# Fourth image's first convolution moved into the start-up, set-up DMAs moved to other queues, and the Winograd part order, residual prefetch and projection placement rearranged

A Trainium2 kernel in Tile, reviewed for correctness before it was run.

## The reference

~~~python
import numpy as np
import jax
import jax.numpy as jnp
def _softmax(x, axis=-1):
    return jax.nn.softmax(x, axis=axis)
def _gelu(x):
    return jax.nn.gelu(x, approximate=True)
def _silu(x):
    return jax.nn.silu(x)
def _sigmoid(x):
    return jax.nn.sigmoid(x)
def _layernorm(x, axis=-1, eps=1e-5):
    m = jnp.mean(x, axis=axis, keepdims=True)
    v = jnp.var(x, axis=axis, keepdims=True)
    return (x - m) / jnp.sqrt(v + eps)
def _scatter_add(tgt, idx, src, axis=0):
    return tgt.at[idx].add(src)
def _segment_sum(src, seg, n):
    return jax.ops.segment_sum(src, seg, n)
kernel_name = 'mk_conv_seq_d2_conv_nchw1024_16bafa'
def setup_inputs(seed: int = 0):
    np.random.seed(seed)
    _w = jnp.asarray
    def _rec_inputs():
        import jax
        import jax.numpy as jnp
        _gk = jax.random.key(seed)
        x = -0.0003929 + 0.9999 * jax.random.normal(jax.random.fold_in(_gk, 1), (16, 1024, 32, 32), jnp.float32)
        return x
    x = _rec_inputs()
    def _L0_conv_setup():
        import jax, jax.numpy as jnp
        import numpy as np
        B, CIN, H, W = (16, 1024, 32, 32)
        WIDTH = 256
        OUT = 1024
        HEADS = WIDTH // 8
        KS = 3
        def unfold3x3(x):
            xp = jnp.pad(x, ((0, 0), (0, 0), (1, 1), (1, 1)))
            h, w = (x.shape[2], x.shape[3])
            patches = [xp[:, :, i:i + h, j:j + w] for i in range(KS) for j in range(KS)]
            return jnp.stack(patches, axis=2)
        def bn(x, s, b):
            return x * s[None, :, None, None] + b[None, :, None, None]
        def conv1x1(x, w):
            return jnp.einsum('bchw,oc->bohw', x, w)
        def self_att(x, wq, bnq_s, bnq_b, wk, bnk_s, bnk_b, wv, bnv_s, bnv_b, pos_h, pos_w, bnatt_s, bnatt_b):
            b, c, h, w = x.shape
            d = c // HEADS
            q = jax.nn.relu(bn(conv1x1(x, wq), bnq_s, bnq_b))
            k = jax.nn.relu(bn(conv1x1(x, wk), bnk_s, bnk_b))
            v = bn(conv1x1(x, wv), bnv_s, bnv_b)
            unfold_k = unfold3x3(k)
            pos = (pos_h + pos_w).reshape(1, c, KS * KS, 1, 1)
            kp = (unfold_k + pos).reshape(b, HEADS, d, KS * KS, h, w)
            qh = q.reshape(b, HEADS, d, h, w)
            attn = jnp.einsum('bgdhw,bgdkhw->bgkhw', qh, kp)
            attn = jax.nn.softmax(attn, axis=2)
            v_unf = unfold3x3(v).reshape(b, HEADS, d, KS * KS, h, w)
            out = jnp.einsum('bgdkhw,bgkhw->bgdhw', v_unf, attn).reshape(b, c, h, w)
            return jax.nn.relu(bn(out, bnatt_s, bnatt_b))
        key = jax.random.key(seed)
        ks = jax.random.split(key, 16)
        f = lambda k, shp, scale: jax.random.normal(k, shp, dtype=jnp.float32) * scale
        inp = {'x': f(ks[0], (B, CIN, H, W), 1.0), 'w_conv1': f(ks[1], (WIDTH, CIN), 1.0 / np.sqrt(CIN)), 'bn1_s': jnp.ones((WIDTH,), jnp.float32), 'bn1_b': jnp.zeros((WIDTH,), jnp.float32), 'wq': f(ks[2], (WIDTH, WIDTH), 1.0 / np.sqrt(WIDTH)), 'bnq_s': jnp.ones((WIDTH,), jnp.float32), 'bnq_b': jnp.zeros((WIDTH,), jnp.float32), 'wk': f(ks[3], (WIDTH, WIDTH), 1.0 / np.sqrt(WIDTH)), 'bnk_s': jnp.ones((WIDTH,), jnp.float32), 'bnk_b': jnp.zeros((WIDTH,), jnp.float32), 'wv': f(ks[4], (WIDTH, WIDTH), 1.0 / np.sqrt(WIDTH)), 'bnv_s': jnp.ones((WIDTH,), jnp.float32), 'bnv_b': jnp.zeros((WIDTH,), jnp.float32), 'pos_h': f(ks[5], (WIDTH, KS, 1), 1.0), 'pos_w': f(ks[6], (WIDTH, 1, KS), 1.0), 'bnatt_s': jnp.ones((WIDTH,), jnp.float32), 'bnatt_b': jnp.zeros((WIDTH,), jnp.float32), 'w_conv3': f(ks[7], (OUT, WIDTH), 1.0 / np.sqrt(WIDTH)), 'bn3_s': jnp.ones((OUT,), jnp.float32), 'bn3_b': jnp.zeros((OUT,), jnp.float32)}
        return inp
    _L0_conv_all = _L0_conv_setup()
    _L0_conv_in = {k: v for k, v in _L0_conv_all.items() if k in ('w_conv1', 'bn1_s', 'bn1_b', 'wq', 'bnq_s', 'bnq_b', 'wk', 'bnk_s', 'bnk_b', 'wv', 'bnv_s', 'bnv_b', 'pos_h', 'pos_w', 'bnatt_s', 'bnatt_b', 'w_conv3', 'bn3_s', 'bn3_b', )}
    del _L0_conv_all
    def _L1_conv_setup():
        import jax, jax.numpy as jnp
        import numpy as np
        EPS = 1e-05
        def _conv(x, w, stride=1, padding=0):
            return jax.lax.conv_general_dilated(x, w, window_strides=(stride, stride), padding=((padding, padding), (padding, padding)), dimension_numbers=('NCHW', 'OIHW', 'NCHW'))
        def _bn(x, gamma, beta, mean, var):
            inv = gamma / jnp.sqrt(var + EPS)
            return x * inv[None, :, None, None] + (beta - mean * inv)[None, :, None, None]
        key = jax.random.key(seed)
        ks = jax.random.split(key, 16)
        B, Cin, H, W = (64, 1024, 28, 28)
        width, Cout = (256, 1024)
        d = {}
        d['x'] = jax.random.normal(ks[0], (B, Cin, H, W), jnp.float32)
        d['w1'] = jax.random.normal(ks[1], (width, Cin, 1, 1), jnp.float32) * 0.03
        d['w2'] = jax.random.normal(ks[2], (width, width, 3, 3), jnp.float32) * 0.02
        d['w3'] = jax.random.normal(ks[3], (Cout, width, 1, 1), jnp.float32) * 0.03
        for i, c in [(1, width), (2, width), (3, Cout)]:
            d[f'g{i}'] = jnp.ones((c,), jnp.float32)
            d[f'b{i}'] = jnp.zeros((c,), jnp.float32)
            d[f'm{i}'] = jax.random.normal(ks[4 + i], (c,), jnp.float32) * 0.1
            d[f'v{i}'] = jax.random.uniform(ks[8 + i], (c,), jnp.float32, 0.5, 1.5)
        return d
    _L1_conv_all = _L1_conv_setup()
    _L1_conv_in = {k: v for k, v in _L1_conv_all.items() if k in ('w1', 'w2', 'w3', 'g1', 'b1', 'm1', 'v1', 'g2', 'b2', 'm2', 'v2', 'g3', 'b3', 'm3', 'v3', )}
    del _L1_conv_all
    return {
        "x": x,
        "L0_conv_w_conv1": _L0_conv_in["w_conv1"],
        "L0_conv_bn1_s": _L0_conv_in["bn1_s"],
        "L0_conv_bn1_b": _L0_conv_in["bn1_b"],
        "L0_conv_wq": _L0_conv_in["wq"],
        "L0_conv_bnq_s": _L0_conv_in["bnq_s"],
        "L0_conv_bnq_b": _L0_conv_in["bnq_b"],
        "L0_conv_wk": _L0_conv_in["wk"],
        "L0_conv_bnk_s": _L0_conv_in["bnk_s"],
        "L0_conv_bnk_b": _L0_conv_in["bnk_b"],
        "L0_conv_wv": _L0_conv_in["wv"],
        "L0_conv_bnv_s": _L0_conv_in["bnv_s"],
        "L0_conv_bnv_b": _L0_conv_in["bnv_b"],
        "L0_conv_pos_h": _L0_conv_in["pos_h"],
        "L0_conv_pos_w": _L0_conv_in["pos_w"],
        "L0_conv_bnatt_s": _L0_conv_in["bnatt_s"],
        "L0_conv_bnatt_b": _L0_conv_in["bnatt_b"],
        "L0_conv_w_conv3": _L0_conv_in["w_conv3"],
        "L0_conv_bn3_s": _L0_conv_in["bn3_s"],
        "L0_conv_bn3_b": _L0_conv_in["bn3_b"],
        "L1_conv_w1": _L1_conv_in["w1"],
        "L1_conv_w2": _L1_conv_in["w2"],
        "L1_conv_w3": _L1_conv_in["w3"],
        "L1_conv_g1": _L1_conv_in["g1"],
        "L1_conv_b1": _L1_conv_in["b1"],
        "L1_conv_m1": _L1_conv_in["m1"],
        "L1_conv_v1": _L1_conv_in["v1"],
        "L1_conv_g2": _L1_conv_in["g2"],
        "L1_conv_b2": _L1_conv_in["b2"],
        "L1_conv_m2": _L1_conv_in["m2"],
        "L1_conv_v2": _L1_conv_in["v2"],
        "L1_conv_g3": _L1_conv_in["g3"],
        "L1_conv_b3": _L1_conv_in["b3"],
        "L1_conv_m3": _L1_conv_in["m3"],
        "L1_conv_v3": _L1_conv_in["v3"],
    }
def reference(x, L0_conv_w_conv1, L0_conv_bn1_s, L0_conv_bn1_b, L0_conv_wq, L0_conv_bnq_s, L0_conv_bnq_b, L0_conv_wk, L0_conv_bnk_s, L0_conv_bnk_b, L0_conv_wv, L0_conv_bnv_s, L0_conv_bnv_b, L0_conv_pos_h, L0_conv_pos_w, L0_conv_bnatt_s, L0_conv_bnatt_b, L0_conv_w_conv3, L0_conv_bn3_s, L0_conv_bn3_b, L1_conv_w1, L1_conv_w2, L1_conv_w3, L1_conv_g1, L1_conv_b1, L1_conv_m1, L1_conv_v1, L1_conv_g2, L1_conv_b2, L1_conv_m2, L1_conv_v2, L1_conv_g3, L1_conv_b3, L1_conv_m3, L1_conv_v3):
    import jax
    import jax.numpy as jnp
    def _L0_conv_ref(x, w_conv1, bn1_s, bn1_b, wq, bnq_s, bnq_b, wk, bnk_s, bnk_b, wv, bnv_s, bnv_b, pos_h, pos_w, bnatt_s, bnatt_b, w_conv3, bn3_s, bn3_b):
        import jax, jax.numpy as jnp
        import numpy as np
        B, CIN, H, W = (16, 1024, 32, 32)
        WIDTH = 256
        OUT = 1024
        HEADS = WIDTH // 8
        KS = 3
        def unfold3x3(x):
            xp = jnp.pad(x, ((0, 0), (0, 0), (1, 1), (1, 1)))
            h, w = (x.shape[2], x.shape[3])
            patches = [xp[:, :, i:i + h, j:j + w] for i in range(KS) for j in range(KS)]
            return jnp.stack(patches, axis=2)
        def bn(x, s, b):
            return x * s[None, :, None, None] + b[None, :, None, None]
        def conv1x1(x, w):
            return jnp.einsum('bchw,oc->bohw', x, w)
        def self_att(x, wq, bnq_s, bnq_b, wk, bnk_s, bnk_b, wv, bnv_s, bnv_b, pos_h, pos_w, bnatt_s, bnatt_b):
            b, c, h, w = x.shape
            d = c // HEADS
            q = jax.nn.relu(bn(conv1x1(x, wq), bnq_s, bnq_b))
            k = jax.nn.relu(bn(conv1x1(x, wk), bnk_s, bnk_b))
            v = bn(conv1x1(x, wv), bnv_s, bnv_b)
            unfold_k = unfold3x3(k)
            pos = (pos_h + pos_w).reshape(1, c, KS * KS, 1, 1)
            kp = (unfold_k + pos).reshape(b, HEADS, d, KS * KS, h, w)
            qh = q.reshape(b, HEADS, d, h, w)
            attn = jnp.einsum('bgdhw,bgdkhw->bgkhw', qh, kp)
            attn = jax.nn.softmax(attn, axis=2)
            v_unf = unfold3x3(v).reshape(b, HEADS, d, KS * KS, h, w)
            out = jnp.einsum('bgdkhw,bgkhw->bgdhw', v_unf, attn).reshape(b, c, h, w)
            return jax.nn.relu(bn(out, bnatt_s, bnatt_b))
        residual = x
        h = jax.nn.relu(bn(conv1x1(x, w_conv1), bn1_s, bn1_b))
        h = self_att(h, wq, bnq_s, bnq_b, wk, bnk_s, bnk_b, wv, bnv_s, bnv_b, pos_h, pos_w, bnatt_s, bnatt_b)
        h = bn(conv1x1(h, w_conv3), bn3_s, bn3_b)
        return jax.nn.relu(h + residual)
    def _L1_conv_ref(x, w1, w2, w3, g1, b1, m1, v1, g2, b2, m2, v2, g3, b3, m3, v3):
        import jax, jax.numpy as jnp
        import numpy as np
        EPS = 1e-05
        def _conv(x, w, stride=1, padding=0):
            return jax.lax.conv_general_dilated(x, w, window_strides=(stride, stride), padding=((padding, padding), (padding, padding)), dimension_numbers=('NCHW', 'OIHW', 'NCHW'))
        def _bn(x, gamma, beta, mean, var):
            inv = gamma / jnp.sqrt(var + EPS)
            return x * inv[None, :, None, None] + (beta - mean * inv)[None, :, None, None]
        out = jax.nn.relu(_bn(_conv(x, w1), g1, b1, m1, v1))
        out = jax.nn.relu(_bn(_conv(out, w2, stride=1, padding=1), g2, b2, m2, v2))
        out = _bn(_conv(out, w3), g3, b3, m3, v3)
        return jax.nn.relu(out + x)
    def _gn(v, G=32, eps=1e-5):
        B_, C_, H_, W_ = v.shape
        g = v.reshape(B_, G, C_ // G, H_, W_)
        m = jnp.mean(g, axis=(2, 3, 4), keepdims=True)
        s = jnp.var(g, axis=(2, 3, 4), keepdims=True)
        return ((g - m) / jnp.sqrt(s + eps)).reshape(v.shape)
    def _ln_c(v, eps=1e-6):
        m = jnp.mean(v, axis=1, keepdims=True)
        s = jnp.var(v, axis=1, keepdims=True)
        return (v - m) / jnp.sqrt(s + eps)
    def _ln_t(v, eps=1e-5):
        m = jnp.mean(v, axis=-1, keepdims=True)
        s = jnp.var(v, axis=-1, keepdims=True)
        return (v - m) / jnp.sqrt(s + eps)
    def _to_tokens(v):
        B_, C_, H_, W_ = v.shape
        return v.reshape(B_, C_, H_ * W_).transpose(0, 2, 1)
    def _from_tokens(t, like):
        B_, C_, H_, W_ = like.shape
        return t.transpose(0, 2, 1).reshape(B_, C_, H_, W_)
    x = _L0_conv_ref(x, L0_conv_w_conv1, L0_conv_bn1_s, L0_conv_bn1_b, L0_conv_wq, L0_conv_bnq_s, L0_conv_bnq_b, L0_conv_wk, L0_conv_bnk_s, L0_conv_bnk_b, L0_conv_wv, L0_conv_bnv_s, L0_conv_bnv_b, L0_conv_pos_h, L0_conv_pos_w, L0_conv_bnatt_s, L0_conv_bnatt_b, L0_conv_w_conv3, L0_conv_bn3_s, L0_conv_bn3_b)
    x = _L1_conv_ref(x, L1_conv_w1, L1_conv_w2, L1_conv_w3, L1_conv_g1, L1_conv_b1, L1_conv_m1, L1_conv_v1, L1_conv_g2, L1_conv_b2, L1_conv_m2, L1_conv_v2, L1_conv_g3, L1_conv_b3, L1_conv_m3, L1_conv_v3)
    return x
~~~

## The kernel before

This version passed the check below.

~~~python
from contextlib import ExitStack
import concourse.bass as bass
import concourse.tile as tile
from concourse import mybir
from concourse._compat import with_exitstack
from concourse.ap import AP
F32 = mybir.dt.float32
AF = mybir.ActivationFunctionType
ALU = mybir.AluOpType
AX = mybir.AxisListType
P = 128
B, C, H, W = 16, 1024, 32, 32
HW = H * W
WID = 256
NC = C // P
NW = WID // P
HALF = HW // 2
HROWS = H // 2
KK = 9
HEAD_DIM = 8
EPS = 1e-5
RELU = AF.Relu
XSTREAM = 4
NJ = 4
JROWS = H // NJ
JPIX = JROWS * W
PW = W + 2
HALO = (JROWS + 2) * PW
NPOS = 4
G = P // HEAD_DIM
NH = NW * G
NU = 4
NT = H // 2
TILES = NT * NT
_PARAMS = [
    ("L0_conv_bn1_s", NW), ("L0_conv_bn1_b", NW),
    ("L0_conv_bnq_s", NW), ("L0_conv_bnq_b", NW),
    ("L0_conv_bnk_s", NW), ("L0_conv_bnk_b", NW),
    ("L0_conv_bnv_s", NW), ("L0_conv_bnv_b", NW),
    ("L0_conv_bnatt_s", NW), ("L0_conv_bnatt_b", NW),
    ("L0_conv_bn3_s", NC), ("L0_conv_bn3_b", NC),
    ("L1_conv_g1", NW), ("L1_conv_g2", NW), ("L1_conv_g3", NC),
    ("L1_conv_b1", NW), ("L1_conv_b2", NW), ("L1_conv_b3", NC),
    ("L1_conv_m1", NW), ("L1_conv_m2", NW), ("L1_conv_m3", NC),
    ("L1_conv_v1", NW), ("L1_conv_v2", NW), ("L1_conv_v3", NC),
    ("L0_conv_pos_h", 3 * NW), ("L0_conv_pos_w", 3 * NW),
]
_COL = {}
_NPAR = 0
for _n, _k in _PARAMS:
    _COL[_n] = _NPAR
    _NPAR += _k
_NBN = NW + NW + NC
@with_exitstack
def sa_bottleneck_kernel(ctx: ExitStack, tc: tile.TileContext, x, w1t, wqkvt, w3t, u1t, u2t, u3t, params, out):
    nc = tc.nc
    ctx.enter_context(tc.manual_schedule())
    const = ctx.enter_context(tc.tile_pool(name="const", bufs=1))
    wpool = ctx.enter_context(tc.tile_pool(name="wpool", bufs=3))
    xpool = ctx.enter_context(tc.tile_pool(name="xpool", bufs=XSTREAM))
    rpool = ctx.enter_context(tc.tile_pool(name="rpool", bufs=NC))
    hpool = ctx.enter_context(tc.tile_pool(name="hpool", bufs=3))
    apool = ctx.enter_context(tc.tile_pool(name="apool", bufs=1))
    ppool = ctx.enter_context(tc.tile_pool(name="ppool", bufs=4))
    zpool = ctx.enter_context(tc.tile_pool(name="zpool", bufs=1))
    psum = ctx.enter_context(tc.tile_pool(name="psum", bufs=4, space=bass.MemoryType.PSUM))
    dram = ctx.enter_context(tc.tile_pool(name="dram", bufs=1, space=bass.MemoryType.DRAM))
    xs, xr = {}, {}
    def load_x(b, c):
        if b < B:
            t = xpool.tile([P, HW], F32, tag="x", name=f"x_{b}_{c}")
            nc.gpsimd.dma_start(t, x[b, c * P : (c + 1) * P, :])
            xs[b, c] = t
    def load_residual(b, c):
        if b < B:
            t = rpool.tile([P, HW], F32, tag="r", name=f"r_{b}_{c}")
            nc.gpsimd.dma_start(t, x[b, c * P : (c + 1) * P, :])
            xr[b, c] = t
    par = const.tile([P, _NPAR], F32, tag="par", name="par")
    nc.scalar.dma_start(par, params)
    uw = dram.tile([NU, P, NW, NU, WID], F32, tag="uw", name="uw")
    ws = dram.tile([2, P, NW, C], F32, tag="ws", name="ws")
    queue, ready = [], []
    def fetch(name, b):
        t = wpool.tile([P, 2048], F32, tag="w", name=f"{name}_{b}")
        if name[0] == "U":
            i = int(name[1])
            nc.sync.dma_start(t, uw[i].rearrange("p m j o -> p (m j o)"))
            ready.append((name, b, t.rearrange("p (m j o) -> p m j o", m=NW, j=NU)))
            return
        if name in ("w3", "u3"):
            nc.sync.dma_start(t, ws[name == "u3"].rearrange("p n o -> p (n o)"))
            ready.append((name, b, t.rearrange("p (n o) -> p n o", n=NW)))
            return
        src, n = {"w1": (w1t, WID), "wqkv": (wqkvt, 3 * WID), "u1": (u1t, WID)}[name]
        chunks = src.shape[0] // P
        view = t[:, : chunks * n].rearrange("p (c n) -> p c n", n=n)
        nc.sync.dma_start(view, src.rearrange("(c p) n -> p c n", p=P))
        ready.append((name, b, view))
    def more_weights():
        if queue:
            fetch(*queue.pop(0))
    def take(name, b):
        at, of, t = ready.pop(0)
        assert (at, of) == (name, b), (at, of, name, b)
        return t
    def col(name, j, n=1):
        return par[:, _COL[name] + j : _COL[name] + j + n]
    def bn_block(name):
        return par[:, _COL[name] : _COL[name] + _NBN]
    bn_inv = const.tile([P, _NBN], F32, tag="bn_inv", name="bn_inv")
    bn_sh = const.tile([P, _NBN], F32, tag="bn_sh", name="bn_sh")
    bn_a = const.tile([P, _NBN], F32, tag="bn_a", name="bn_a")
    bn_r = const.tile([P, _NBN], F32, tag="bn_r", name="bn_r")
    bn_t = const.tile([P, _NBN], F32, tag="bn_t", name="bn_t")
    nc.vector.tensor_scalar(bn_a, bn_block("L1_conv_v1"), EPS, None, ALU.add)
    nc.scalar.activation(bn_r, bn_a, AF.Sqrt)
    nc.vector.reciprocal(bn_t, bn_r)
    nc.vector.tensor_mul(bn_t, bn_t, bn_a)
    nc.vector.tensor_add(bn_t, bn_t, bn_r)
    nc.vector.tensor_scalar(bn_t, bn_t, 0.5, None, ALU.mult)
    nc.vector.reciprocal(bn_r, bn_t)
    nc.vector.tensor_mul(bn_inv, bn_r, bn_block("L1_conv_g1"))
    nc.vector.tensor_mul(bn_t, bn_inv, bn_block("L1_conv_m1"))
    nc.vector.tensor_sub(bn_sh, bn_block("L1_conv_b1"), bn_t)
    members = const.tile([P, G], F32, tag="members", name="members")
    nc.gpsimd.memset(members, 1.0)
    for base, sign in ((0, 1), (HEAD_DIM - 1, -1)):
        nc.gpsimd.affine_select(
            out=members,
            in_=members,
            compare_op=ALU.is_ge,
            fill=0.0,
            base=base,
            pattern=[[-sign * HEAD_DIM, G]],
            channel_multiplier=sign,
        )
    offsets = const.tile([P, NW, NPOS], F32, tag="offsets", name="offsets")
    pos = const.tile([P, NW, G, NPOS], F32, tag="pos", name="pos")
    for n in range(NW):
        for half, name in enumerate(("L0_conv_pos_h", "L0_conv_pos_w")):
            nc.vector.tensor_tensor(
                offsets[:, n, 2 * half : 2 * half + 2],
                col(name, 3 * n, 2),
                col(name, 3 * n + 2).to_broadcast([P, 2]),
                ALU.subtract,
            )
        nc.vector.tensor_tensor(
            pos[:, n],
            members.unsqueeze(2).to_broadcast([P, G, NPOS]),
            offsets[:, n].unsqueeze(1).to_broadcast([P, G, NPOS]),
            ALU.mult,
        )
    ones = const.tile([P, P], F32, tag="ones", name="ones")
    nc.gpsimd.memset(ones, 1.0)
    eye = const.tile([P, P], F32, tag="eye", name="eye")
    nc.gpsimd.affine_select(
        out=eye, in_=ones, compare_op=ALU.is_equal, fill=0.0, base=0, pattern=[[-1, P]], channel_multiplier=1
    )
    def scaled_weights(which, src, scale):
        t = ppool.tile([P, NW, C], F32, tag="t", name="scaled")
        nc.scalar.dma_start(t, src.rearrange("(n p) o -> p n o", p=P))
        diag = ppool.tile([P, 2 * HW], F32, tag="t", name="diag")[:, :C]
        nc.vector.tensor_tensor(
            diag.rearrange("p (o m) -> p o m", m=P),
            eye.unsqueeze(1).to_broadcast([P, NC, P]),
            scale.unsqueeze(2).to_broadcast([P, NC, P]),
            ALU.mult,
        )
        row = psum.tile([P, C], F32, tag="ps", name="row")
        for half in range(2):
            nc.tensor.matmul(row[:, halves(half)], ones, diag[:, halves(half)], start=True, stop=True)
        for n in range(NW):
            nc.vector.tensor_tensor(t[:, n, :], t[:, n, :], row, ALU.mult)
        nc.scalar.dma_start(ws[which], t)
    def spread(g, dst, shape):
        s = rpool.tile([P, HW], F32, tag="r", name="s")[:, :shape]
        t = rpool.tile([P, HW], F32, tag="r", name="t")[:, :shape]
        nc.vector.tensor_add(s, g(0), g(2))
        nc.vector.tensor_scalar(t, g(1), 0.5, None, ALU.mult)
        nc.vector.scalar_tensor_tensor(dst(1), s, 0.5, t, ALU.mult, ALU.add)
        nc.vector.scalar_tensor_tensor(dst(2), s, 0.5, t, ALU.mult, ALU.subtract)
    def winograd_weights():
        for m in range(NW):
            g = []
            for i in range(3):
                t = rpool.tile([P, HW], F32, tag="r", name="g")[:, : 3 * WID]
                nc.scalar.dma_start(t, u2t[m * P : (m + 1) * P, i * 3 * WID : (i + 1) * 3 * WID])
                g.append(t)
            mid = [rpool.tile([P, HW], F32, tag="r", name="mid")[:, : 3 * WID] for _ in range(2)]
            spread(lambda i: g[i], lambda i: mid[i - 1], 3 * WID)
            for i, row in enumerate((g[0], mid[0], mid[1], g[2])):
                u = ppool.tile([P, 2 * HW], F32, tag="t", name="u")[:, : NU * WID]
                u = u.rearrange("p (j o) -> p j o", j=NU)
                row = row.rearrange("p (j o) -> p j o", j=3)
                spread(lambda j: row[:, j, :], lambda j: u[:, j, :], WID)
                nc.scalar.activation(u[:, 0, :], row[:, 0, :], AF.Identity)
                nc.scalar.activation(u[:, 3, :], row[:, 2, :], AF.Identity)
                nc.scalar.dma_start(uw[i][:, m], u)
            yield
    pads = []
    for name in ("kp", "vh"):
        t = const.tile([P, NW, H + 2, PW], F32, tag=name, name=name)
        nc.gpsimd.memset(t, 0.0)
        pads.append(t)
    kp, vh = pads
    def inside(t, n):
        return t[:, n, 1 : 1 + H, 1 : 1 + W]
    def rows(ap):
        return ap.rearrange("p (r w) -> p r w", w=W)
    def halves(half):
        return slice(half * HALF, (half + 1) * HALF)
    def reduce_conv(chunk, wt, evict):
        ps = [psum.tile([P, HW], F32, tag="ps", name="ps") for _ in range(NW)]
        for c in range(NC):
            src = chunk(c)
            for n in range(NW):
                for half in range(2):
                    nc.tensor.matmul(
                        ps[n][:, halves(half)],
                        wt[:, c, n * P : (n + 1) * P],
                        src[:, halves(half)],
                        start=(c == 0),
                        stop=(c == NC - 1),
                    )
            if c == NC - 1:
                for n in range(NW):
                    evict(n, ps[n])
                more_weights()
            yield c
    class Expand:
        def __init__(self, b, shift):
            self.b, self.shift, self.ahead = b, shift, []
        def seed(self):
            ps = psum.tile([P, HW], F32, tag="ps", name="ps")
            nc.scalar.activation(ps, xr[self.b, len(self.ahead)], AF.Identity)
            self.ahead.append(ps)
        def chunks(self, wt, src, then):
            for o in range(NC):
                ps = self.ahead[o]
                for half in range(2):
                    for n in range(NW):
                        nc.tensor.matmul(
                            ps[:, halves(half)],
                            wt[:, n, o * P : (o + 1) * P],
                            src[:, n, halves(half)],
                            start=False,
                            stop=(n == NW - 1),
                            skip_group_check=True,
                        )
                (self.seed if o + 2 < NC else then)()
                nc.scalar.activation(xr[self.b, o], ps, RELU, bias=self.shift(o), scale=1.0)
                if o == NC - 1:
                    more_weights()
                yield o
    def nothing():
        pass
    def first_conv(b):
        w1 = take("w1", b)
        h = hpool.tile([P, NW, HW], F32, tag="h", name=f"h_{b}")
        def evict(n, ps):
            nc.scalar.activation(
                h[:, n, :], ps, RELU, bias=col("L0_conv_bn1_b", n), scale=col("L0_conv_bn1_s", n)
            )
        hidden[b] = h
        for c in reduce_conv(lambda c: xs.pop((b, c)), w1, evict):
            c += XSTREAM
            load_x(b + c // NC, c % NC)
            yield c - XSTREAM
    hidden, projected, attended = {}, {}, {}
    def by_quarter(name, width, per):
        t = dram.tile([NJ, NW, P * per // HEAD_DIM, width], F32, tag=name, name=name)
        return t.rearrange("j n c w -> n c j w"), t.rearrange("j n (g d) w -> (j n g) (d w)", d=per)
    def project(b):
        wqkv = take("wqkv", b)
        h = hidden.pop(b)
        def conv(which, n):
            ps = psum.tile([P, HW], F32, tag="ps", name="ps")
            at = which * WID + n * P
            for half in range(2):
                for m in range(NW):
                    nc.tensor.matmul(
                        ps[:, halves(half)],
                        wqkv[:, m, at : at + P],
                        h[:, m, halves(half)],
                        start=(m == 0),
                        stop=(m == NW - 1),
                    )
            return ps
        def norm(dst, src, name, n, func):
            nc.scalar.activation(
                dst, src, func,
                bias=col(f"L0_conv_{name}_b", n), scale=col(f"L0_conv_{name}_s", n),
            )
        def halo(name, which, func, pad):
            t = apool.tile([P, HEAD_DIM, HALO], F32, tag=name, name=f"{name}_{b}")
            moved[name] = t.rearrange("p d (r w) -> p d r w", w=PW)
            room, back = by_quarter(name, HALO, HEAD_DIM)
            for n in range(NW):
                norm(inside(pad, n), rows(conv(which, n)), name, n, func)
                block = pad[:, n]
                nc.sync.dma_start(
                    room[n], AP(block.tensor, block.offset, [block.ap[0], [JROWS * PW, NJ], [1, HALO]])
                )
                if n == NW - 1:
                    nc.gpsimd.dma_start(t.rearrange("p d w -> p (d w)"), back)
                yield name, n
        moved = projected[b] = {}
        yield from halo("bnk", 1, RELU, kp)
        q = ppool.tile([P, NW, HW], F32, tag="t", name=f"q_{b}")
        moved["q"] = apool.tile([P, HEAD_DIM, JPIX], F32, tag="qc", name=f"qc_{b}")
        room, back = by_quarter("q", JPIX, HEAD_DIM)
        for n in range(NW):
            norm(q[:, n, :], conv(0, n), "bnq", n, RELU)
            nc.sync.dma_start(room[n], q[:, n, :].rearrange("p (j w) -> p j w", j=NJ))
            if n == NW - 1:
                nc.gpsimd.dma_start(moved["q"].rearrange("p d w -> p (d w)"), back)
            yield "q", n
        for at in halo("bnv", 2, AF.Identity, vh):
            if at[1] == 0:
                ps = psum.tile([P, HW], F32, tag="ps", name="ps")
                for half in range(2):
                    for n in range(NW):
                        nc.tensor.matmul(
                            ps[n * G * NPOS : (n + 1) * G * NPOS, halves(half)],
                            pos[:, n].rearrange("p g t -> p (g t)"),
                            q[:, n, halves(half)],
                            start=True,
                            stop=True,
                        )
                by_offset = ppool.tile([P, 2 * HW], F32, tag="t", name="by_offset")[:, :HW]
                nc.scalar.activation(by_offset, ps, AF.Identity)
                pc = apool.tile([P, NPOS, JPIX], F32, tag="pc", name=f"pc_{b}")
                room, back = by_quarter("pos", JPIX, NPOS)
                by_offset = by_offset.rearrange("p (j w) -> p j w", j=NJ)
                for n in range(NW):
                    nc.sync.dma_start(room[n], by_offset[n * G * NPOS : (n + 1) * G * NPOS])
                nc.gpsimd.dma_start(pc.rearrange("p t w -> p (t w)"), back)
                moved["pos"] = pc
            else:
                more_weights()
            yield at
    def by_row(t):
        return t.rearrange("p d (r w) -> p d r w", w=W)
    def logits(b):
        qc, kc, pc = (projected[b][name] for name in ("q", "bnk", "pos"))
        e = apool.tile([P, KK, JPIX], F32, tag="e", name=f"e_{b}")
        for k in range(KK):
            i, j = divmod(k, 3)
            t = ppool.tile([P, HEAD_DIM, JPIX], F32, tag="t", name="prod")
            nc.vector.tensor_tensor(
                by_row(t), by_row(qc), kc[:, :, i : i + JROWS, j : j + W], ALU.mult
            )
            nc.vector.tensor_add(t[:, 0:4], t[:, 0:4], t[:, 4:8])
            nc.vector.tensor_add(t[:, 0:2], t[:, 0:2], t[:, 2:4])
            nc.vector.tensor_add(e[:, k, :], t[:, 0], t[:, 1])
            yield 4.6
        by_tap = e.rearrange("p (i j) n -> p i j n", i=3)
        shape = [P, 2, 3, JPIX]
        part = by_tap[:, 0:2]
        nc.vector.tensor_tensor(part, part, pc[:, 0:2].unsqueeze(2).to_broadcast(shape), ALU.add)
        shape = [P, 3, 2, JPIX]
        part = by_tap[:, :, 0:2]
        nc.vector.tensor_tensor(part, part, pc[:, 2:4].unsqueeze(1).to_broadcast(shape), ALU.add)
        yield 3.5
        def tree(op, dst):
            t = ppool.tile([P, 2 * HW], F32, tag="t", name="tree")[:, :HW]
            t = t.rearrange("p (k n) -> p k n", k=4)
            nc.vector.tensor_tensor(t, e[:, 0:4, :], e[:, 4:8, :], op)
            nc.vector.tensor_tensor(t[:, 0:2, :], t[:, 0:2, :], t[:, 2:4, :], op)
            nc.vector.tensor_tensor(dst, t[:, 0, :], t[:, 1, :], op)
            nc.vector.tensor_tensor(dst, dst, e[:, 8, :], op)
        mx = apool.tile([P, JPIX], F32, tag="mx", name="mx")
        tree(ALU.max, mx)
        yield 2.7
        nc.vector.tensor_tensor(e, e, mx.unsqueeze(1).to_broadcast([P, KK, JPIX]), ALU.subtract)
        yield 2.6
        yield 2.5
        nc.scalar.activation(e, e, AF.Exp)
        yield 3.0
        se = apool.tile([P, JPIX], F32, tag="se", name="se")
        tree(ALU.add, se)
        nc.vector.reciprocal(se, se)
        yield 3.9
        weights_of[b] = e, se
    weights_of = {}
    def weighted(b):
        e, se = weights_of.pop(b)
        vc = projected.pop(b)["bnv"]
        acc = ppool.tile([P, HEAD_DIM, JPIX], F32, tag="t", name="acc")
        def term(k, dst):
            i, j = divmod(k, 3)
            nc.vector.tensor_tensor(
                by_row(dst),
                rows(e[:, k, :]).unsqueeze(1).to_broadcast([P, HEAD_DIM, JROWS, W]),
                vc[:, :, i : i + JROWS, j : j + W],
                ALU.mult,
            )
        term(0, acc)
        yield 2.3
        for k in range(1, KK):
            t = ppool.tile([P, HEAD_DIM, JPIX], F32, tag="t", name="term")
            term(k, t)
            nc.vector.tensor_add(acc, acc, t)
            yield 4.6
        nc.vector.tensor_mul(acc, acc, se.unsqueeze(1).to_broadcast([P, HEAD_DIM, JPIX]))
        a = hpool.tile([P, NW, HW], F32, tag="h", name=f"a_{b}")
        room, back = by_quarter("a", JPIX, HEAD_DIM)
        nc.sync.dma_start(back, acc.rearrange("p d w -> p (d w)"))
        for n in range(NW):
            nc.gpsimd.dma_start(a[:, n, :].rearrange("p (j w) -> p j w", j=NJ), room[n])
        attended[b] = a
        yield 2.3
    def finish_attended(b):
        for n in range(NW):
            nc.scalar.activation(
                attended[b][:, n, :], attended[b][:, n, :], RELU,
                bias=col("L0_conv_bnatt_b", n), scale=col("L0_conv_bnatt_s", n),
            )
    def attend(b):
        yield from logits(b)
        yield from weighted(b)
    def last_conv(b):
        return Expand(b, lambda o: col("L0_conv_bn3_b", o))
    def reduce_one(b):
        def evict(n, ps):
            nc.scalar.activation(
                inside(vh, n), rows(ps), RELU, bias=bn_sh[:, n : n + 1], scale=bn_inv[:, n : n + 1]
            )
        yield from reduce_conv(lambda c: xr[b, c], take("u1", b), evict)
    def transform(b):
        SIGNS = ((0, 2, ALU.subtract), (1, 2, ALU.add), (2, 1, ALU.subtract), (1, 3, ALU.subtract))
        for i0, i1, op in SIGNS:
            t = zpool.tile([P, NW, NT, PW], F32, tag="tv", name="tv")
            nc.vector.tensor_tensor(
                t, vh[:, :, i0 : i0 + 2 * NT - 1 : 2, :], vh[:, :, i1 : i1 + 2 * NT - 1 : 2, :], op
            )
            v = ppool.tile([P, NU, NW, TILES], F32, tag="t", name="v")
            for j, (j0, j1, opj) in enumerate(SIGNS):
                nc.vector.tensor_tensor(
                    v[:, j].rearrange("p n (r w) -> p n r w", w=NT),
                    t[:, :, :, j0 : j0 + 2 * NT - 1 : 2],
                    t[:, :, :, j1 : j1 + 2 * NT - 1 : 2],
                    opj,
                )
            yield v
    def winograd_conv(b, forms, early):
        h2 = hpool.tile([P, NW, HW], F32, tag="h", name=f"h2_{b}")
        hidden_one[b] = h2
        image = h2.rearrange("p n (r two w) -> p two (n r) w", two=2, w=W)
        even, odd = ([image[:, parity, :, at::2] for at in range(2)] for parity in range(2))
        us, sums, firsts, diffs = {}, {}, {}, {}
        def small(name, bufs=2):
            return zpool.tile([P, NW * TILES], F32, tag=name, name=name, bufs=bufs)
        def by_tile(ap):
            return ap.rearrange("p (r w) -> p r w", w=NT)
        def products(i, j, at, start):
            if i not in us:
                us[i] = take(f"U{i}", b), early.pop(0)
                sums[i] = psum.tile([P, 2, NW * TILES], F32, tag="ps", name="ps")
            u, v = us[i]
            for n in range(NW):
                for m in range(NW):
                    nc.tensor.matmul(
                        sums[i][:, at, n * TILES : (n + 1) * TILES],
                        u[:, m, j, n * P : (n + 1) * P],
                        v[:, j, m, :],
                        start=(start and m == 0 and n == 0),
                        stop=(m == NW - 1),
                        skip_group_check=True,
                    )
        def first(i):
            products(i, 1, 0, True)
            firsts[i] = small("m1")
            nc.scalar.activation(firsts[i], sums[i][:, 0], AF.Identity)
        def third(i):
            products(i, 3, 1, True)
        def second(i):
            products(i, 2, 0, False)
            both = small("m12")
            nc.scalar.activation(both, sums[i][:, 0], AF.Identity)
            diffs[i] = small("d", 1)
            nc.vector.scalar_tensor_tensor(diffs[i], firsts[i], 2.0, both, ALU.mult, ALU.subtract)
        def last(i):
            products(i, 0, 0, False)
            more_weights()
            one, three = (by_tile(sums[i][:, at]) for at in range(2))
            two = by_tile(diffs[i])
            if i < 2:
                to = (even, odd)[i]
                nc.vector.tensor_tensor(to[1], two, three, ALU.subtract)
                nc.scalar.activation(to[0], one, AF.Identity)
                if i == 1:
                    for at in range(2):
                        nc.vector.tensor_tensor(even[at], even[at], odd[at], ALU.add)
            else:
                nc.vector.tensor_tensor(two, two, three, ALU.subtract)
                for at, z in enumerate((one, two)):
                    if i == 2:
                        nc.vector.tensor_tensor(even[at], even[at], z, ALU.add)
                    nc.vector.tensor_tensor(odd[at], odd[at], z, ALU.subtract)
            if i == 0:
                early.append(next(forms))
        early.append(next(forms))
        for part, i in (
            (first, 0), (third, 0), (first, 1), (second, 0), (third, 1), (last, 0), (second, 1),
            (first, 2), (third, 2), (last, 1), (second, 2), (first, 3), (last, 2), (second, 3),
            (third, 3), (last, 3),
        ):
            part(i)
            yield part, i
    hidden_one = {}
    def finish_winograd(b):
        h2 = hidden_one[b]
        for n in range(NW):
            nc.scalar.activation(
                h2[:, n, :], h2[:, n, :], RELU,
                bias=bn_sh[:, NW + n : NW + n + 1], scale=bn_inv[:, NW + n : NW + n + 1],
            )
    def expand_last(b):
        return Expand(b, lambda o: bn_sh[:, 2 * NW + o : 2 * NW + o + 1])
    class Side:
        def __init__(self):
            self.parts, self.owed = None, 0.0
        def start(self, parts):
            self.finish()
            self.parts, self.owed = parts, 0.0
        def leave(self, us):
            if self.parts is None:
                return
            self.owed += us
            while self.owed > 0:
                cost = next(self.parts, None)
                if cost is None:
                    self.parts = None
                    return
                self.owed -= cost
        def finish(self):
            self.leave(1e9)
    side = Side()
    def along(main, us):
        for _ in main:
            side.leave(us)
    BEHIND = 3
    def cycle(b, conv3):
        for o in conv3.chunks(take("w3", b), attended.pop(b), nothing):
            if o < BEHIND and b > 0:
                load_residual(b, NC - BEHIND + o)
            side.leave(3.0)
        along(reduce_one(b), 3.0)
        forms = transform(b)
        early = []
        if 0 < b and b + 2 < B:
            for c in first_conv(b + 2):
                if c in (0, 3):
                    early.append(next(forms))
                else:
                    side.leave(3.0)
        else:
            early += [next(forms), next(forms)]
        last = expand_last(b)
        more = b + 2 < B
        for at, _ in enumerate(winograd_conv(b, forms, early)):
            if not more and at in (12, 14):
                last.seed()
        if more:
            for at in project(b + 2):
                if at == ("bnk", 0):
                    finish_winograd(b)
                elif at == ("q", 1):
                    side.finish()
                    last.seed()
                elif at == ("bnv", 0):
                    last.seed()
                side.leave(3.0)
            side.start(attend(b + 2))
        else:
            side.finish()
            finish_winograd(b)
        following = last_conv(b + 1) if b + 1 < B else None
        for o in last.chunks(
            take("u3", b), hidden_one.pop(b), following.seed if following else nothing
        ):
            nc.scalar.dma_start(out[b, o * P : (o + 1) * P, :], xr.pop((b, o)))
            if o >= BEHIND:
                load_residual(b + 1, o - BEHIND)
            if o == 4 and following:
                finish_attended(b + 1)
            side.leave(3.0)
        return following
    queue += [("w1", 0), ("wqkv", 0), ("w1", 1), ("w1", 2), ("wqkv", 1)]
    for b in range(B):
        queue += [("w3", b), ("u1", b)]
        if 0 < b and b + 2 < B:
            queue.append(("w1", b + 2))
        queue += [(f"U{i}", b) for i in range(NU)]
        if b + 2 < B:
            queue.append(("wqkv", b + 2))
        queue.append(("u3", b))
    load_x(0, 0)
    more_weights()
    for c in range(1, XSTREAM):
        load_x(0, c)
    more_weights()
    more_weights()
    forms = winograd_weights()
    for c in first_conv(0):
        if c in (2, 4):
            next(forms)
    scaled_weights(0, w3t, col("L0_conv_bn3_s", 0, NC))
    scaled_weights(1, u3t, bn_inv[:, 2 * NW : 2 * NW + NC])
    along(project(0), 0.0)
    for c in range(NC):
        load_residual(0, c)
    side.start(attend(0))
    along(first_conv(1), 3.4)
    along(first_conv(2), 3.4)
    conv3 = last_conv(0)
    for at in project(1):
        if at == ("q", 1):
            side.finish()
            conv3.seed()
        elif at == ("bnv", 0):
            conv3.seed()
        side.leave(3.4)
    finish_attended(0)
    side.start(attend(1))
    for b in range(B):
        conv3 = cycle(b, conv3)
def kernel(**inputs):
    import numpy as _np
    import concourse.bacc as _bacc
    import concourse.tile as _tile
    from concourse import mybir as _mybir
    from concourse.bass_utils import run_bass_kernel_spmd as _run
    a = {name: _np.asarray(v) for name, v in inputs.items()}
    def columns(v):
        v = v.reshape(-1, P, v.size // v.shape[0])
        return v.transpose(1, 0, 2).reshape(P, -1)
    layout = {
        "x": a["x"].reshape(B, C, HW),
        "w1t": a["L0_conv_w_conv1"].T,
        "wqkvt": _np.concatenate([a[f"L0_conv_w{n}"].T for n in "qkv"], axis=1),
        "w3t": a["L0_conv_w_conv3"].T,
        "u1t": a["L1_conv_w1"].reshape(WID, C).T,
        "u2t": a["L1_conv_w2"].transpose(1, 2, 3, 0).reshape(WID, KK * WID),
        "u3t": a["L1_conv_w3"].reshape(C, WID).T,
        "params": _np.concatenate([columns(a[name]) for name, _ in _PARAMS], axis=1),
    }
    nc = _bacc.Bacc("TRN2", target_bir_lowering=False, num_devices=1)
    arrays, args = {}, []
    for name, v in layout.items():
        v = _np.ascontiguousarray(v)
        arrays[f"in_{name}_dram"] = v
        args.append(
            nc.dram_tensor(f"in_{name}_dram", v.shape, _mybir.dt.from_np(v.dtype), kind="ExternalInput").ap()
        )
    args.append(nc.dram_tensor("out_0_dram", (B, C, HW), _mybir.dt.float32, kind="ExternalOutput").ap())
    with _tile.TileContext(nc) as tc:
        sa_bottleneck_kernel(tc, *args)
    r = _run(nc, [arrays], core_ids=[0])
    return r.results[0]["out_0_dram"].reshape(B, C, H, W)
~~~

## The change

The change runs the first convolution of four images before the main loop, so that cycles 0 and 1 place their projection after the last expansion. Set-up weight traffic moves to the sync queue, and the early `x` loads move to the scalar queue, so that the first matmuls start sooner. The Winograd parts are reordered so that PE has independent products while ACT and DVE evacuate. A second `d` buffer supports that order, and `se` shares the slot of `mx` to pay for it.

~~~diff
--- before.py
+++ after.py
@@ -20,8 +20,9 @@
 HEAD_DIM = 8
 EPS = 1e-5
 RELU = AF.Relu
 XSTREAM = 4
+AHEAD = 4
 NJ = 4
 JROWS = H // NJ
 JPIX = JROWS * W
 PW = W + 2
@@ -68,9 +69,9 @@
     xs, xr = {}, {}
     def load_x(b, c):
         if b < B:
             t = xpool.tile([P, HW], F32, tag="x", name=f"x_{b}_{c}")
-            nc.gpsimd.dma_start(t, x[b, c * P : (c + 1) * P, :])
+            (nc.scalar if b < AHEAD else nc.gpsimd).dma_start(t, x[b, c * P : (c + 1) * P, :])
             xs[b, c] = t
     def load_residual(b, c):
         if b < B:
             t = rpool.tile([P, HW], F32, tag="r", name=f"r_{b}_{c}")
@@ -94,9 +95,14 @@
             return
         src, n = {"w1": (w1t, WID), "wqkv": (wqkvt, 3 * WID), "u1": (u1t, WID)}[name]
         chunks = src.shape[0] // P
         view = t[:, : chunks * n].rearrange("p (c n) -> p c n", n=n)
-        nc.sync.dma_start(view, src.rearrange("(c p) n -> p c n", p=P))
+        src = src.rearrange("(c p) n -> p c n", p=P)
+        if b == 0 and name == "w1":
+            for c in range(chunks):
+                nc.sync.dma_start(view[:, c], src[:, c])
+        else:
+            nc.sync.dma_start(view, src)
         ready.append((name, b, view))
     def more_weights():
         if queue:
             fetch(*queue.pop(0))
@@ -156,11 +162,9 @@
     eye = const.tile([P, P], F32, tag="eye", name="eye")
     nc.gpsimd.affine_select(
         out=eye, in_=ones, compare_op=ALU.is_equal, fill=0.0, base=0, pattern=[[-1, P]], channel_multiplier=1
     )
-    def scaled_weights(which, src, scale):
-        t = ppool.tile([P, NW, C], F32, tag="t", name="scaled")
-        nc.scalar.dma_start(t, src.rearrange("(n p) o -> p n o", p=P))
+    def scale_row(scale):
         diag = ppool.tile([P, 2 * HW], F32, tag="t", name="diag")[:, :C]
         nc.vector.tensor_tensor(
             diag.rearrange("p (o m) -> p o m", m=P),
             eye.unsqueeze(1).to_broadcast([P, NC, P]),
@@ -169,11 +173,15 @@
         )
         row = psum.tile([P, C], F32, tag="ps", name="row")
         for half in range(2):
             nc.tensor.matmul(row[:, halves(half)], ones, diag[:, halves(half)], start=True, stop=True)
+        return row
+    def scaled_weights(which, src, row):
+        t = ppool.tile([P, NW, C], F32, tag="t", name="scaled")
+        nc.sync.dma_start(t, src.rearrange("(n p) o -> p n o", p=P))
         for n in range(NW):
             nc.vector.tensor_tensor(t[:, n, :], t[:, n, :], row, ALU.mult)
-        nc.scalar.dma_start(ws[which], t)
+        nc.sync.dma_start(ws[which], t)
     def spread(g, dst, shape):
         s = rpool.tile([P, HW], F32, tag="r", name="s")[:, :shape]
         t = rpool.tile([P, HW], F32, tag="r", name="t")[:, :shape]
         nc.vector.tensor_add(s, g(0), g(2))
@@ -184,20 +192,20 @@
         for m in range(NW):
             g = []
             for i in range(3):
                 t = rpool.tile([P, HW], F32, tag="r", name="g")[:, : 3 * WID]
-                nc.scalar.dma_start(t, u2t[m * P : (m + 1) * P, i * 3 * WID : (i + 1) * 3 * WID])
+                nc.sync.dma_start(t, u2t[m * P : (m + 1) * P, i * 3 * WID : (i + 1) * 3 * WID])
                 g.append(t)
             mid = [rpool.tile([P, HW], F32, tag="r", name="mid")[:, : 3 * WID] for _ in range(2)]
             spread(lambda i: g[i], lambda i: mid[i - 1], 3 * WID)
             for i, row in enumerate((g[0], mid[0], mid[1], g[2])):
                 u = ppool.tile([P, 2 * HW], F32, tag="t", name="u")[:, : NU * WID]
                 u = u.rearrange("p (j o) -> p j o", j=NU)
                 row = row.rearrange("p (j o) -> p j o", j=3)
                 spread(lambda j: row[:, j, :], lambda j: u[:, j, :], WID)
-                nc.scalar.activation(u[:, 0, :], row[:, 0, :], AF.Identity)
-                nc.scalar.activation(u[:, 3, :], row[:, 2, :], AF.Identity)
-                nc.scalar.dma_start(uw[i][:, m], u)
+                nc.vector.tensor_copy(u[:, 0, :], row[:, 0, :])
+                nc.vector.tensor_copy(u[:, 3, :], row[:, 2, :])
+                nc.sync.dma_start(uw[i][:, m], u)
             yield
     pads = []
     for name in ("kp", "vh"):
         t = const.tile([P, NW, H + 2, PW], F32, tag=name, name=name)
@@ -377,9 +385,9 @@
         yield 2.6
         yield 2.5
         nc.scalar.activation(e, e, AF.Exp)
         yield 3.0
-        se = apool.tile([P, JPIX], F32, tag="se", name="se")
+        se = apool.tile([P, JPIX], F32, tag="mx", name="se")
         tree(ALU.add, se)
         nc.vector.reciprocal(se, se)
         yield 3.9
         weights_of[b] = e, se
@@ -449,10 +457,10 @@
         hidden_one[b] = h2
         image = h2.rearrange("p n (r two w) -> p two (n r) w", two=2, w=W)
         even, odd = ([image[:, parity, :, at::2] for at in range(2)] for parity in range(2))
         us, sums, firsts, diffs = {}, {}, {}, {}
-        def small(name, bufs=2):
-            return zpool.tile([P, NW * TILES], F32, tag=name, name=name, bufs=bufs)
+        def small(name):
+            return zpool.tile([P, NW * TILES], F32, tag=name, name=name, bufs=2)
         def by_tile(ap):
             return ap.rearrange("p (r w) -> p r w", w=NT)
         def products(i, j, at, start):
             if i not in us:
@@ -478,9 +486,9 @@
         def second(i):
             products(i, 2, 0, False)
             both = small("m12")
             nc.scalar.activation(both, sums[i][:, 0], AF.Identity)
-            diffs[i] = small("d", 1)
+            diffs[i] = small("d")
             nc.vector.scalar_tensor_tensor(diffs[i], firsts[i], 2.0, both, ALU.mult, ALU.subtract)
         def last(i):
             products(i, 0, 0, False)
             more_weights()
@@ -502,11 +510,11 @@
             if i == 0:
                 early.append(next(forms))
         early.append(next(forms))
         for part, i in (
-            (first, 0), (third, 0), (first, 1), (second, 0), (third, 1), (last, 0), (second, 1),
-            (first, 2), (third, 2), (last, 1), (second, 2), (first, 3), (last, 2), (second, 3),
-            (third, 3), (last, 3),
+            (third, 0), (first, 0), (third, 1), (second, 0), (first, 1), (last, 0), (second, 1),
+            (third, 2), (first, 2), (last, 1), (third, 3), (first, 3), (second, 2), (second, 3),
+            (last, 2), (last, 3),
         ):
             part(i)
             yield part, i
     hidden_one = {}
@@ -540,90 +548,97 @@
     side = Side()
     def along(main, us):
         for _ in main:
             side.leave(us)
-    BEHIND = 3
+    BEHIND = 1
     def cycle(b, conv3):
         for o in conv3.chunks(take("w3", b), attended.pop(b), nothing):
             if o < BEHIND and b > 0:
                 load_residual(b, NC - BEHIND + o)
             side.leave(3.0)
         along(reduce_one(b), 3.0)
         forms = transform(b)
         early = []
-        if 0 < b and b + 2 < B:
+        if has_first(b):
             for c in first_conv(b + 2):
                 if c in (0, 3):
                     early.append(next(forms))
                 else:
                     side.leave(3.0)
         else:
             early += [next(forms), next(forms)]
         last = expand_last(b)
-        more = b + 2 < B
+        more, late = b + 2 < B, b + 2 < AHEAD
         for at, _ in enumerate(winograd_conv(b, forms, early)):
-            if not more and at in (12, 14):
+            if (late or not more) and at in (12, 14):
                 last.seed()
-        if more:
+        def projections():
             for at in project(b + 2):
-                if at == ("bnk", 0):
+                if at == ("bnk", 0) and not late:
                     finish_winograd(b)
                 elif at == ("q", 1):
                     side.finish()
-                    last.seed()
-                elif at == ("bnv", 0):
+                    if not late:
+                        last.seed()
+                elif at == ("bnv", 0) and not late:
                     last.seed()
                 side.leave(3.0)
             side.start(attend(b + 2))
+        if more and not late:
+            projections()
         else:
-            side.finish()
             finish_winograd(b)
         following = last_conv(b + 1) if b + 1 < B else None
         for o in last.chunks(
             take("u3", b), hidden_one.pop(b), following.seed if following else nothing
         ):
             nc.scalar.dma_start(out[b, o * P : (o + 1) * P, :], xr.pop((b, o)))
             if o >= BEHIND:
                 load_residual(b + 1, o - BEHIND)
-            if o == 4 and following:
+            if o == 4 and following and not late:
+                side.finish() if not more else None
                 finish_attended(b + 1)
             side.leave(3.0)
+        if late:
+            projections()
+            finish_attended(b + 1)
         return following
-    queue += [("w1", 0), ("wqkv", 0), ("w1", 1), ("w1", 2), ("wqkv", 1)]
+    def has_first(b):
+        return AHEAD <= b + 2 < B
+    queue += [("w1", 0), ("wqkv", 0), ("w1", 1), ("w1", 2), ("wqkv", 1), ("w1", 3)]
     for b in range(B):
         queue += [("w3", b), ("u1", b)]
-        if 0 < b and b + 2 < B:
+        if has_first(b):
             queue.append(("w1", b + 2))
         queue += [(f"U{i}", b) for i in range(NU)]
+        after = [("u3", b)]
         if b + 2 < B:
-            queue.append(("wqkv", b + 2))
-        queue.append(("u3", b))
+            after.insert(1 if b + 2 < AHEAD else 0, ("wqkv", b + 2))
+        queue += after
     load_x(0, 0)
     more_weights()
     for c in range(1, XSTREAM):
         load_x(0, c)
     more_weights()
     more_weights()
-    forms = winograd_weights()
-    for c in first_conv(0):
-        if c in (2, 4):
-            next(forms)
-    scaled_weights(0, w3t, col("L0_conv_bn3_s", 0, NC))
-    scaled_weights(1, u3t, bn_inv[:, 2 * NW : 2 * NW + NC])
+    scales = [scale_row(col("L0_conv_bn3_s", 0, NC)), scale_row(bn_inv[:, 2 * NW : 2 * NW + NC])]
+    scaled_weights(0, w3t, scales[0])
+    scaled_weights(1, u3t, scales[1])
+    for _ in winograd_weights():
+        pass
+    along(first_conv(0), 0.0)
     along(project(0), 0.0)
     for c in range(NC):
         load_residual(0, c)
     side.start(attend(0))
     along(first_conv(1), 3.4)
     along(first_conv(2), 3.4)
+    along(project(1), 3.4)
+    along(first_conv(3), 3.4)
+    side.finish()
     conv3 = last_conv(0)
-    for at in project(1):
-        if at == ("q", 1):
-            side.finish()
-            conv3.seed()
-        elif at == ("bnv", 0):
-            conv3.seed()
-        side.leave(3.4)
+    for _ in range(2):
+        conv3.seed()
     finish_attended(0)
     side.start(attend(1))
     for b in range(B):
         conv3 = cycle(b, conv3)
~~~

## The check

The check is the build for the chip, then a run in the instruction-level simulator with its race detector on. The run must end, and the outputs must be finite and agree with the reference within bounds. The ways it can end:

A. it passes
B. a data race: two accesses to the same memory (SBUF, PSUM or DRAM) that nothing orders, a PSUM bank conflict among them
C. a semaphore race: a wait that different increments can meet, or an increment or clear that is not ordered with a wait and can change what the wait sees
D. deadlock or hang: instructions wait on each other for ever, whether the build finds the cycle, the simulator stops, or the run times out
E. NaN or inf turns up in an output or on the way
F. wrong values: finite, but they differ from the reference by more than the check allows
G. a read of memory that was never written or still holds another tile's data, or an access out of bounds
H. the build refuses the kernel: no space, an operand or instruction that the hardware rules do not allow, or a check of the builder such as low-precision accumulation
I. the chip stops the program with an error

## The review, before the run

**Weights.** The fetch order is w1_0, wqkv_0, w1_1, w1_2, wqkv_1, w1_3, then per cycle w3, u1, [w1], U0–U3. After these, cycles 0 and 1 fetch u3 then wqkv, and later cycles wqkv then u3. The takes follow the same order. Each `more_weights()` follows the last use of a weight, so three slots suffice. U3 is fetched in `last(0)` and taken at `(third, 3)`, five parts later.

**Winograd order.** Every `i` runs third, first, second, last, and the `last` parts stay in order 0 to 3. `sums` has at most two live tiles. `m1` has two (2 and 3), and so does `d`, which now has two buffers. `third` starts bank 1 and `first` starts bank 0, so neither clears the other. v3 is written in `last(0)`, after v0's final read. With `acc` live, that makes four `t` tiles in four slots.

**PSUM seeds.** Seeding with ACT and `start=False` needs the written bits set (Trainium skill, "PSUM — Partial Sum Buffer"). Each earlier user leaves all 512 columns of both banks written on every quadrant, and 24 PSUM tiles precede the first seed. At parts 12 and 14 the live count is three of four. In cycles 0 and 1 the two `following` seeds stay live through `project`, which needs one slot at a time. The previous version already held seeds across other allocations, so slots are not a strict ring.

**hpool, 3 slots.** Before cycle 0: h_2, h_3, a_0. Winograd 0: h_2, h_3, h2_0. a_1 appears at `("q", 1)` in `projections()`, after h2_0's last read. From cycle 2: h, h2, a. It never exceeds three.

**rpool.** With `BEHIND = 1`, residuals 0 to 6 of b+1 load during the last expansion and residual 7 at o = 0 of the next cycle. Its seed comes at o = 5. At most eight are live.

**SBUF per partition.** const 20832, w 24576, x 16384, r 32768, h 24576, a 44288, t 32768, z 16640: 212832 bytes. About 208 KiB (212992) is usable, so it fits barely. Without the shared `mx` slot it would not. `se` is first written after the subtract that reads `mx`, and `se` is last read before the next `mx`; all of this runs on DVE.

**Queues.** `ws` and `uw` are now written and read back on sync. They are DRAM pool tiles, so the read waits on the write's completion. For their slots, scalar `x` loads wait only on earlier matmuls. Splitting w1 keeps the shapes `[P, n]`.

**Least trusted place.** `along(project(1), 3.4)` has lost its `side.finish()` at `("q", 1)`. `bnv` has one buffer. The `nc.gpsimd.dma_start(t, back)` for bnv_1 is traced after 21 leaves, 71.4 µs of budget. `weighted(0)` begins at 59.6, so only terms 0 to 3 are traced by then, and terms 4 to 8 read bnv_0 later in the code. The gpsimd queue must therefore wait for vector work that is traced later.

A real cycle would need that vector work to depend on gpsimd. It needs e_0, bnv_0 and `t` slots, which PE, ACT and sync free. `first_conv(3)` loads its `x` on scalar; only image 4's `x` and a_0 queue behind bnv_1. So with each engine in its own order there is no cycle. If the manual schedule hands out slots strictly in trace order, the build would report a deadlock here.

bnk, qc and pc are safe: their readers are all traced once the budget passes 41.4, and the first overwrite is traced at 57.8. In the loop, `side.finish()` at `("q", 1)` still precedes bnv.

**Tail.** Cycle 14 finishes attend(15) at o == 4, before `finish_attended(15)`. Cycle 15 has no side work.

**Numerics.** Winograd signs and accumulation are unchanged. The edge copies of `u` merely move to DVE.

Chances: A 0.60, B 0.03, C 0.01, D 0.23, E 0.01, F 0.04, G 0.02, H 0.05, I 0.01.

Forecast: A

## The result

The version passed the check. It also gave the right result on a Trainium2 chip.

## An earlier try

An earlier version of this change deadlocked:

~~~text
DeadlockException: Deadlock detected!
Tile r_1_0_1055 (needed by I-1056, InstDMACopy from kernel.py::78) is waiting for a slot of tag 'r' of pool 'rpool' (bufs=8); all of that tag's slots are held by r_0_0_395, r_0_1_397, r_0_2_399, r_0_3_401, r_0_4_403, r_0_5_405, r_0_6_407, r_0_7_409.
Tile d_1013 (needed by I-1014, InstTensorScalarPtr from kernel.py::491) is waiting for a slot of tag 'd' (without tag= or offset=, a tile's tag is its name) of pool 'zpool' (bufs=1); all of that tag's slots are held by d_1003.
Tile u1_1_1130 (needed by I-1131, InstDMACopy from kernel.py::104) is waiting for a slot of tag 'w' of pool 'wpool' (bufs=3); all of that tag's slots are held by u3_0_980, w3_1_1032, wqkv_2_1019.
If the tiles on a line above must be live at the same time, raise bufs= for their tag or give some of them another tag.
  line 674, in kernel: with _tile.TileContext(nc) as tc:
~~~

From that version to this one:

~~~diff
--- before.py
+++ after.py
@@ -386,7 +386,7 @@
         yield 2.5
         nc.scalar.activation(e, e, AF.Exp)
         yield 3.0
-        se = apool.tile([P, JPIX], F32, tag="se", name="se")
+        se = apool.tile([P, JPIX], F32, tag="mx", name="se")
         tree(ALU.add, se)
         nc.vector.reciprocal(se, se)
         yield 3.9
@@ -458,8 +458,8 @@
         image = h2.rearrange("p n (r two w) -> p two (n r) w", two=2, w=W)
         even, odd = ([image[:, parity, :, at::2] for at in range(2)] for parity in range(2))
         us, sums, firsts, diffs = {}, {}, {}, {}
-        def small(name, bufs=2):
-            return zpool.tile([P, NW * TILES], F32, tag=name, name=name, bufs=bufs)
+        def small(name):
+            return zpool.tile([P, NW * TILES], F32, tag=name, name=name, bufs=2)
         def by_tile(ap):
             return ap.rearrange("p (r w) -> p r w", w=NT)
         def products(i, j, at, start):
@@ -487,7 +487,7 @@
             products(i, 2, 0, False)
             both = small("m12")
             nc.scalar.activation(both, sums[i][:, 0], AF.Identity)
-            diffs[i] = small("d", 1)
+            diffs[i] = small("d")
             nc.vector.scalar_tensor_tensor(diffs[i], firsts[i], 2.0, both, ALU.mult, ALU.subtract)
         def last(i):
             products(i, 0, 0, False)
~~~

## Which parts matter

Each of these was run through the same check:

- the change without its part at lines 197 to 454 (from `nc.scalar.activation(u[:, 0, :], row[:, 0, :], AF.Identity)`) of the kernel before: was refused by the build ("ValueError: Not enough space for pool "zpool" with 16.25 kb per partition, max_allocated=0 in MemoryType.SB. There was 15.25 kb per partition left /   Pool allocated at kernel.py:66 /   line 675, in kernel: sa_bottleneck_kernel(tc, *args)")

## Why

**The `d` buffer.** The new part order ends `(third, 3), (first, 3), (second, 2), (second, 3), (last, 2), (last, 3)`. `second(i)` writes `diffs[i]` and `last(i)` is its last reader. `second(2)` takes a slot, `second(3)` asks for another, and the reads that free the first come in `last(2)`, later in the code.

All three run on DVE, and the kernel enters `tc.manual_schedule()`. With one slot, the write in `second(3)` waits for a read queued behind it. The old order put `(last, 2)` before `(second, 3)`, so one slot was enough.

The earlier try shows this. It had the new order and `small("d", 1)`, and `d_1013` waited for the slot held by `d_1003`. Counting `more_weights()` calls places them: in cycle 0, `last(1)` fetches `u3_0` (980), `last(2)` fetches `wqkv_2` (1019) and `last(3)` fetches `w3_1` (1032). Both `d` tiles fall between 980 and 1019, where the code has `second(2)` and then `second(3)`.

The `r_1_0` and `u1_1` lines of that message are consequences by the code. Both tiles are asked for inside the last expansion of image 0. They need `xr` and `u3` released there, and its matmuls need the `h2` that `last(2)` and `last(3)` write.

**Paying for it.** A second `d` buffer costs NW × TILES × 4 = 2048 bytes per partition and brings `zpool` to 16.25 kb. The run without the part at lines 197 to 454 was refused with 15.25 kb left. Only one line of that part changes a pool's size: `se` with `tag="mx"`, which saves JPIX × 4 = 1024 bytes. The part also holds the definition of `small`, but its old form gives `small("d")` two buffers as well. As printed, 15.25 plus 1 is exactly 16.25, so there is no visible slack.

**The shared slot.** `apool` has one buffer. `mx` is last read by `nc.vector.tensor_tensor(e, e, mx...)`, and `se` is first written after the Exp. `se` is last read by `tensor_mul(acc, acc, se...)`. The next `mx` comes only in a later `attend`, and `Side.start` calls `self.finish()` first. Starting the next logits before the old weighted sum had ended would make that `mx` wait for a reader traced later (not run).

**`bnv_1` on the gpsimd queue.** `along(project(1), 3.4)` traces its load after 21 leaves, or 71.4 of budget. Terms 4 to 8 of `weighted(0)`, which read `bnv_0`, are traced later. So a gpsimd DMA waits for later DVE work. That work needs `e_0`, `bnv_0` and `t` slots, and none of these comes from gpsimd after that point. `first_conv(3)` loads chunks 4 to 7 of image 3 on `nc.scalar`, because `b < AHEAD`; its loads for image 4 go on gpsimd. Had the loads of image 3 stayed on gpsimd, PE would have queued behind `bnv_1` in that stretch; whether that would close a cycle is not run.

**PSUM.** `third` starts bank 1 and `first` starts bank 0 of the same `sums` tile, so neither clears the other. Each started group writes all 512 columns, so the written bits are set when `Expand` seeds with ACT and uses `start=False`. At the seeds after parts 12 and 14, three of four tiles are live.

**Residuals.** With `BEHIND = 1`, `load_residual(b + 1, o - 1)` follows the output DMA of chunk `o - 1` in code. Chunk 7 is loaded at `o == 0` of the next cycle and seeded at `o == 5`.

**DRAM scratch.** `ws` and `uw` are written and read back on sync. One queue does not order a read after a write. They are `dram` pool tiles, so Tile's tracking orders them.

**Not settled.** No run isolates the queue moves, `BEHIND`, the late projections or the `tensor_copy` pair. Nothing shown says whether the version is faster.

## On a chip

The seeded expansions rely on PSUM written bits, which the skill's PSUM page says persist between kernels on a chip. By the code, started matmuls set them before each seed, and the chip run gave the right result. No timing on the chip is shown.

## The review in hindsight

The forecast was right. Two steps carried it, and the other runs bear out both.

The first is "`m1` has two (2 and 3), and so does `d`, which now has two buffers." Counting live `d` tiles against the new part order is exactly the check that the earlier try failed.

The second is "Without the shared `mx` slot it would not." The run with that part left out was refused for space in `zpool`, short by 1 kb.

One number is loose. The review totals 212832 bytes against 212992, which would leave 160 spare. The tool's 15.25 kb left without the sharing, plus the 1 kb saved, is exactly the 16.25 kb needed. The total or the assumed capacity is therefore off by a small amount, though the verdict on fit holds.

The 0.23 on D rested on `bnv_1`, whose load waits for DVE terms traced later. The review traced what those terms need and found no gpsimd work behind the wait, which the pass agrees with.

## What to carry to other kernels

When the parts of a software pipeline are reordered, recount for every tag how many tiles are written before the first one's last reader, because a single buffer that fitted the old order can deadlock in the new one. When a deadlock message lists several tiles, place each in code order: a waiter whose slot is freed by an instruction behind it on the same engine can be the root, and the others may only follow from it. Before adding a buffer, add up the bytes per partition, since here one extra 2 kb buffer fitted only because two tiles with disjoint lives shared a slot.
